# Bounding how many row scatters and row gathers the GpSimd queue keeps outstanding in the expert-routing phase

A Trainium2 kernel in raw Bass, reviewed for correctness before it was run.

## The reference

~~~python
import numpy as np
import jax
import jax.numpy as jnp
def _softmax(x, axis=-1):
    return jax.nn.softmax(x, axis=axis)
def _gelu(x):
    return jax.nn.gelu(x, approximate=True)
def _silu(x):
    return jax.nn.silu(x)
def _sigmoid(x):
    return jax.nn.sigmoid(x)
def _layernorm(x, axis=-1, eps=1e-05):
    m = jnp.mean(x, axis=axis, keepdims=True)
    v = jnp.var(x, axis=axis, keepdims=True)
    return (x - m) / jnp.sqrt(v + eps)
def _scatter_add(tgt, idx, src, axis=0):
    return tgt.at[idx].add(src)
def _segment_sum(src, seg, n):
    return jax.ops.segment_sum(src, seg, n)
kernel_name = 'mk_seq_postln_d1_jaxref_r8_ae1b4d'
def setup_inputs(seed: int=0):
    np.random.seed(seed)
    _w = jnp.asarray
    def _L0_attn_setup():
        import jax, jax.numpy as jnp
        import numpy as np
        D_MODEL = 256
        H = 16
        D_K = D_MODEL // H
        key = jax.random.key(seed)
        ks = jax.random.split(key, 9)
        b, n, d = (2, 256, D_MODEL)
        s = 1.0 / np.sqrt(d)
        return {'x': jax.random.normal(ks[0], (b, n, d), jnp.float32), 'Wq': jax.random.normal(ks[1], (d, d), jnp.float32) * s, 'bq': jax.random.normal(ks[2], (d,), jnp.float32) * 0.01, 'Wk': jax.random.normal(ks[3], (d, d), jnp.float32) * s, 'bk': jax.random.normal(ks[4], (d,), jnp.float32) * 0.01, 'Wv': jax.random.normal(ks[5], (d, d), jnp.float32) * s, 'bv': jax.random.normal(ks[6], (d,), jnp.float32) * 0.01, 'Wo': jax.random.normal(ks[7], (d, d), jnp.float32) * s, 'bo': jax.random.normal(ks[8], (d,), jnp.float32) * 0.01}
    _L0_attn_in = _L0_attn_setup()
    def _L0_ffn_setup():
        import jax, jax.numpy as jnp
        import numpy as np
        B, S, H = (1, 128, 256)
        F = 128
        E = 16
        K = 2
        NS = 1
        ROUTE_SCALE = 1.0
        key = jax.random.key(seed)
        ks = jax.random.split(key, 8)
        def w(k, shape, fan_in):
            return jax.random.normal(k, shape, jnp.float32) * fan_in ** (-0.5)
        return {'hidden_states': jax.random.normal(ks[0], (B, S, H), jnp.float32), 'gate_w': w(ks[1], (H, E), H), 'expert_bias': jnp.zeros((E,), jnp.float32), 'shared_gate_w': w(ks[2], (H, F * NS), H), 'shared_up_w': w(ks[3], (H, F * NS), H), 'shared_down_w': w(ks[4], (F * NS, H), F * NS), 'experts_gate_up': w(ks[5], (E, H, 2 * F), H), 'experts_down': w(ks[6], (E, F, H), F)}
    _L0_ffn_in = _L0_ffn_setup()
    _d = {'L0_attn_x': _L0_attn_in['x'], 'L0_attn_Wq': _L0_attn_in['Wq'], 'L0_attn_bq': _L0_attn_in['bq'], 'L0_attn_Wk': _L0_attn_in['Wk'], 'L0_attn_bk': _L0_attn_in['bk'], 'L0_attn_Wv': _L0_attn_in['Wv'], 'L0_attn_bv': _L0_attn_in['bv'], 'L0_attn_Wo': _L0_attn_in['Wo'], 'L0_attn_bo': _L0_attn_in['bo'], 'L0_ffn_gate_w': _L0_ffn_in['gate_w'], 'L0_ffn_expert_bias': _L0_ffn_in['expert_bias'], 'L0_ffn_shared_gate_w': _L0_ffn_in['shared_gate_w'], 'L0_ffn_shared_up_w': _L0_ffn_in['shared_up_w'], 'L0_ffn_shared_down_w': _L0_ffn_in['shared_down_w'], 'L0_ffn_experts_gate_up': _L0_ffn_in['experts_gate_up'], 'L0_ffn_experts_down': _L0_ffn_in['experts_down']}
    _x0 = _d['L0_attn_x']
    _d['L0_attn_x'] = jax.random.normal(jax.random.fold_in(jax.random.key(seed), 1), (4, 1024, 256), dtype=_x0.dtype)
    del _x0
    return _d
def reference(L0_attn_x, L0_attn_Wq, L0_attn_bq, L0_attn_Wk, L0_attn_bk, L0_attn_Wv, L0_attn_bv, L0_attn_Wo, L0_attn_bo, L0_ffn_gate_w, L0_ffn_expert_bias, L0_ffn_shared_gate_w, L0_ffn_shared_up_w, L0_ffn_shared_down_w, L0_ffn_experts_gate_up, L0_ffn_experts_down):
    def _L0_attn_ref(x, Wq, bq, Wk, bk, Wv, bv, Wo, bo):
        import jax, jax.numpy as jnp
        import numpy as np
        D_MODEL = 256
        H = 16
        D_K = D_MODEL // H
        b, n, d = x.shape
        h, dk = (H, D_K)
        def split_heads(t):
            return t.reshape(b, n, h, dk).transpose(0, 2, 1, 3)
        q = split_heads(x @ Wq + bq)
        k = split_heads(x @ Wk + bk)
        v = split_heads(x @ Wv + bv)
        scores = jnp.einsum('bhqd,bhkd->bhqk', q, k) / jnp.sqrt(jnp.float32(dk))
        causal = jnp.tril(jnp.ones((n, n), dtype=bool))
        scores = jnp.where(causal[None, None], scores, -jnp.inf)
        attn = jax.nn.softmax(scores, axis=-1)
        out = jnp.einsum('bhqk,bhkd->bhqd', attn, v)
        out = out.transpose(0, 2, 1, 3).reshape(b, n, d)
        return out @ Wo + bo
    def _L0_ffn_ref(hidden_states, gate_w, expert_bias, shared_gate_w, shared_up_w, shared_down_w, experts_gate_up, experts_down):
        import jax, jax.numpy as jnp
        import numpy as np
        B, S, H = (1, 128, 256)
        F = 128
        E = 16
        K = 2
        NS = 1
        ROUTE_SCALE = 1.0
        b, s, h = hidden_states.shape
        x = hidden_states.reshape(-1, h)
        T = x.shape[0]
        router_logits = (x @ gate_w).astype(jnp.float32)
        scores = jax.nn.sigmoid(router_logits)
        _, selected = jax.lax.top_k(scores + expert_bias[None, :], K)
        top_scores = jnp.take_along_axis(scores, selected, axis=1)
        top_scores = top_scores / (top_scores.sum(-1, keepdims=True) + 1e-20)
        top_scores = top_scores * ROUTE_SCALE
        shared = jax.nn.silu(x @ shared_gate_w) * (x @ shared_up_w) @ shared_down_w
        comb = jnp.zeros((T, E), jnp.float32).at[jnp.arange(T)[:, None], selected].add(top_scores)
        routed = jnp.zeros_like(x)
        for e in range(E):
            gu = x @ experts_gate_up[e]
            g, u = jnp.split(gu, 2, axis=-1)
            routed = routed + comb[:, e:e + 1] * (jax.nn.silu(g) * u @ experts_down[e])
        return (shared + routed).reshape(b, s, h)
    x = L0_attn_x
    x = _layernorm(x + _L0_attn_ref(x, L0_attn_Wq, L0_attn_bq, L0_attn_Wk, L0_attn_bk, L0_attn_Wv, L0_attn_bv, L0_attn_Wo, L0_attn_bo), axis=-1)
    x = _layernorm(x + _L0_ffn_ref(x, L0_ffn_gate_w, L0_ffn_expert_bias, L0_ffn_shared_gate_w, L0_ffn_shared_up_w, L0_ffn_shared_down_w, L0_ffn_experts_gate_up, L0_ffn_experts_down), axis=-1)
    return x
_drawn_inputs = setup_inputs
def setup_inputs(seed=0):
    import zlib
    import numpy as np
    out = dict(_drawn_inputs(seed))
    spreads = {'L0_ffn_expert_bias': (0.0, 0.1)}
    factors = {'L0_attn_bq': 8.0, 'L0_attn_bk': 8.0}
    for name, (base, spread) in spreads.items():
        noise = np.random.default_rng([zlib.crc32(name.encode()), seed]).standard_normal(out[name].shape)
        drawn = base * np.exp(spread * noise) if base else spread * noise
        out[name] = jnp.asarray(drawn.astype(out[name].dtype))
    for name, factor in factors.items():
        out[name] = (out[name] * factor).astype(out[name].dtype)
    return out
~~~

## The kernel before

This version passed the check below.

Parts that the change does not touch are left out, as marked.

~~~python
from contextlib import ExitStack
import numpy as np
import concourse.bass as bass
from concourse import mybir
F32 = mybir.dt.float32
BF16 = mybir.dt.bfloat16
I32 = mybir.dt.int32
U32 = mybir.dt.uint32
ALU = mybir.AluOpType
ACT = mybir.ActivationFunctionType
AX = mybir.AxisListType
CONSTANTS = 6
P = 128
B, N, D = 4, 1024, 256
H, DK = 16, 16
DC = D // P
GH = 4
GROUPS = H // GH
GW = GH * DK
STEPS = B * GROUPS
CH = 512
HALVES = N // CH
CT = CH // P
NT = N // P
TILES = B * NT
E, F, TOPK = 16, 128, 2
EPS = 1e-5
NEG = -1e30
PRODUCTS = [(0, 0), (0, 1), (1, 0), (0, 2), (2, 0), (1, 1)]
KS = len(PRODUCTS) * DK
KM = KS + 3
UNITS = [(qc, kt) for qc in range(HALVES) for kt in range(CT * (qc + 1))]
NU = len(UNITS)
DIAG = [u for u, (qc, kt) in enumerate(UNITS) if kt >= CT * qc]
PSLOTS = 3
MAXES = []
for qt in range(NT):
    for half in range(qt // CT + 1):
        w = min(CH, (qt + 1) * P - half * CH)
        heads = 4 if w == P else 2 if w == 2 * P else 1
        MAXES += [(qt, h, heads, half, w) for h in range(0, GH, heads)]
NM = len(MAXES)
NM0 = sum(m[0] < CT for m in MAXES)
STACKS = 3
RING = [4, 5, 7]
def unit_width(u):
    qc, kt = UNITS[u]
    return CH - max(0, P * (kt - CT * qc))
def attention_order():
    main = [("scores", 0, 0), ("scores", 0, 1), ("weigh", -1, 0)]
    for u in range(NU - 1):
        main += [("scores", u + 1, 0), ("scores", u + 1, 1), ("weigh", u, 0)]
    cost = [unit_width(u) * (2 if what == "weigh" else 1) for what, u, _ in main]
    pieces = [m[2] * m[4] + 60 for m in MAXES]
    order, n, done, spent = [], 0, 0, 0
    for item, c in zip(main, cost):
        order.append(item)
        if item == ("scores", 1, 1):
            order.append(("turn_max", 1, 0))
        if item == ("weigh", 1, 0):
            order.append(("turn_out", 1, 0))
        if item == ("weigh", 5, 0):
            order.append(("turn_out", 0, 0))
        done += c
        while n < NM and (spent + pieces[n] / 2) / sum(pieces) <= done / sum(cost):
            order.append(("max", n, 0))
            spent += pieces[n]
            n += 1
            if n == NM0 + TURN_AFTER:
                order.append(("turn_max", 0, 0))
    assert n == NM
    return order
TURN_AFTER = 3
ORDER = attention_order()
RING_USERS = [item for item in ORDER if item[0] in ("max", "turn_max", "turn_out")]
assert len(RING_USERS) % len(RING) == 0
def ring_bank(item):
    return RING[RING_USERS.index(item) % len(RING)]
def present(item, first, last):
    if last:
        return item in (("turn_max", 1, 0), ("turn_out", 1, 0), ("turn_out", 0, 0))
    return not (first and item == ("turn_out", 1, 0))
def ring_before(item, first, last, second=False):
    at = RING_USERS.index(item) - len(RING)
    while at >= 0:
        if present(RING_USERS[at], first, last):
            return RING_USERS[at], 0
        at -= len(RING)
    if first:
        return None, 0
    at += len(RING_USERS)
    while not present(RING_USERS[at], second, False):
        at -= len(RING)
    return RING_USERS[at], 1
EARLY = [("max", n) for n in range(NM)]
EARLY.insert(NM0 + TURN_AFTER, ("turn_max", 0))
EARLY_BANKS = [6, 7]
EARLY_CHUNKS = 3
def early_share(c, g):
    slot = (c - (2 * B - EARLY_CHUNKS)) * 6 + g
    if slot < 0:
        return []
    per = len(EARLY) / (6 * EARLY_CHUNKS)
    return list(range(round(slot * per), round((slot + 1) * per)))
SECTIONS = 2
CHUNKS = B * HALVES
SEC_CHUNKS = CHUNKS // SECTIONS
SEC_TILES = TILES // SECTIONS
SEC_BLOCKS = SEC_TILES * TOPK + E
SEC_PAIRS = SEC_BLOCKS // 2
SEC_ROWS = SEC_BLOCKS * P
PAIRS = SECTIONS * SEC_PAIRS
FILLS = 4
ZEROS = 1024
ZSLOTS = 5
def wait_count(eng, sem, value):
    if isinstance(value, int) and value <= 0:
        return
    eng.wait_ge(sem, value)
def wait_apart(eng, sem, value, waited):
    eng.wait_ge(sem, value)
    eng.sem_inc(waited, 1)
def staggered(eng, stages, count, base=0, turns=None, until=None, beside=None):
    lag = max(b for b, _ in stages)
    def turn(t, k2, r):
        for behind, stage in stages:
            if isinstance(t, int) and not base <= t - behind < base + count:
                continue
            stage(t - behind, k2 + (r - behind) // 2, (r - behind) % 2)
    low, high = turns or (base, base + count + lag)
    start = max(base + lag + 2, low)
    start += start % 2
    end = min(base + count, high, until or high) // 2 * 2
    if start >= end:
        start = end = high
    for t in range(low, start):
        turn(t, t // 2, t % 2)
    if start < end:
        with eng.Fori(start // 2, end // 2) as j:
            turn(2 * j, j, 0)
            turn(2 * j + 1, j, 1)
    for t in range(end, high):
        turn(t, t // 2, t % 2)
        if beside is not None:
            beside(t)
def build(nc, x, xT, Wq, bq, Wk, bk, Wv, bv, Wo, bo, gate_w, expert_bias, sg_w, su_w, sd_w, gu_w, down_w, out):
    with ExitStack() as ctx:
        def sb(name, shape, dt):
            return ctx.enter_context(nc.sbuf_tensor(name, shape, dt))
        def sem(name):
            return ctx.enter_context(nc.semaphore(name))
        def dram(name, shape, dt):
            return nc.dram_tensor(name, shape, dt, kind="Internal").ap()
        qk_parts = dram("qk_parts", (2, 3, B * D, N), BF16)
        y_sorted = [dram(f"y_sorted{g}", (SEC_ROWS, D), F32) for g in range(SECTIONS)]
        z_sorted = [dram(f"z_sorted{g}", (SEC_ROWS, D), F32) for g in range(SECTIONS)]
        ps = ctx.enter_context(nc.psum_tensor("ps", [P, 8, CH], F32))
        wqk = sb("wqk", [P, 2, DC, D], F32)
        wv = sb("wv", [P, DC, D], F32)
        wo = sb("wo", [P, DC, D], F32)
        bqk = sb("bqk", [P, 2, DC], F32)
        bv_all = sb("bv_all", [P, D], F32)
        bo_all = sb("bo_all", [P, D], F32)
        gate = sb("gate", [P, DC, E], F32)
        ebias = sb("ebias", [P, E], F32)
        wsg = sb("wsg", [P, DC, F], F32)
        wsu = sb("wsu", [P, DC, F], F32)
        wsd = sb("wsd", [P, D], F32)
        wgu = sb("wgu", [P, E, DC, 2 * F], F32)
        wdn = sb("wdn", [P, E, D], F32)
        ident = sb("ident", [P, P], F32)
        ident_b = sb("ident_b", [P, P], BF16)
        mask_b = sb("mask_b", [P, P], BF16)
        before_b = sb("before_b", [P, P], BF16)
        ones_b = sb("ones_b", [P, P], BF16)
        iota_e = sb("iota_e", [P, E], F32)
        iota_blk = sb("iota_blk", [P, SEC_BLOCKS], F32)
        minus_half = sb("minus_half", [P, CT], F32)
        v_all = sb("v_all", [P, STEPS, NT, GW], F32)
        y_all = v_all[:, :, :, :].rearrange("p a b c -> p (a b c)").rearrange("p (t d) -> p t d", d=D)
        a_all = sb("a_all", [P, STEPS, NT, GW], F32)
        sh_all = a_all[:, :, :, :].rearrange("p a b c -> p (a b c)").rearrange("p (t d) -> p t d", d=D)
        stacks = sb("stacks", [P, 2, 2, GH, N], BF16)
        yT_all = stacks[:, :, :, :, :].rearrange("p a b c d -> p (a b c d)").bitcast(F32) \
            .rearrange("p (c t) -> p c t", c=DC)
        work = sb("work", [P, 8192], F32)
        def piece(at, *dims):
            n = int(np.prod(dims))
            v = work[:, at:at + n]
            if len(dims) == 2:
                v = v.rearrange("p (a b) -> p a b", b=dims[1])
            if len(dims) == 3:
                v = v.rearrange("p (a b c) -> p a b c", b=dims[1], c=dims[2])
            return v
        wqk_loaded = [sem("wq_loaded"), sem("wk_loaded")]
        bqk_loaded = sem("bqk_loaded")
        wv_loaded = sem("wv_loaded")
        bv_loaded = sem("bv_loaded")
        const_ready = sem("const_ready")
        const_zeroed = sem("const_zeroed")
        dve_waited = sem("dve_waited")
        pool_waited = sem("pool_waited")
        third = wgu[:, :, :, :].rearrange("p e c n -> p (e c n)")[:, 0:2 * GH * N // 2].bitcast(BF16) \
            .rearrange("p (s h t) -> p s h t", s=2, h=GH)
        qs = [stacks[:, 0, 0], stacks[:, 1, 0], third[:, 0]]
        ks = [stacks[:, 0, 1], stacks[:, 1, 1], third[:, 1]]
        ones_ready = sem("ones_ready")
        vg_ready = sem("vg_ready")
        stack_loaded = [sem(f"stack_loaded{r}") for r in range(STACKS)]
        def load_stacks(sp, i, r):
            for n, (qp, kp) in enumerate(PRODUCTS):
                for s, (dst, part) in enumerate(((qs, qp), (ks, kp))):
                    sp.dma_start(dst[r][n * DK:(n + 1) * DK],
                                 qk_parts[s, part, bass.ds(i * GW, GW), :]
                                 .rearrange("(h d) t -> d h t", d=DK)).then_inc(stack_loaded[r], 16)
        held = ctx.enter_context(ExitStack())
        vg = [held.enter_context(nc.sbuf_tensor(f"vg{r}", [P, NT, GH, 32], F32)) for r in range(2)]
        vg.append(work[:, 6144:7168].rearrange("p (t h e) -> p t h e", t=NT, h=GH))
        oT = [held.enter_context(nc.sbuf_tensor(f"oT{r}", [P, CH], F32)) for r in range(2)]
        mT = [held.enter_context(nc.sbuf_tensor(f"mT{r}", [3 * GH, CH], BF16)) for r in range(2)]
        recip = held.enter_context(nc.sbuf_tensor("recip", [P, CT, GH], F32))
        m_neg = held.enter_context(nc.sbuf_tensor("m_neg", [P, NT, GH], F32))
        m_neg_late = held.enter_context(nc.sbuf_tensor("m_neg_late", [P, CT, GH], F32))
        m_rest = held.enter_context(nc.sbuf_tensor("m_rest", [P, NT, GH], F32))
        m_parts = held.enter_context(nc.sbuf_tensor("m_parts", [P, NT, 3, GH], BF16))
# ... lines 226 to 287 left out
        with ExitStack() as c1:
# ... lines 289 to 424 left out
            def _(pe):
# ... lines 426 to 438 left out
                def project(c, b, half):
                    pe.wait_ge(xt_loaded[half], 16 * b + 16)
                    for t in range(4):
                        if isinstance(c, int) and c == 0 and t % 2 == 0:
                            pe.wait_ge(wqk_loaded[t // 2], 16)
                        wait_count(pe, rest_ready[t], c)
# ... lines 445 to 450 left out
                    for i in range(2):
                        if isinstance(c, int) and c == 0 and i == 0:
                            pe.wait_ge(wv_loaded, 16)
                        wait_count(pe, v_copied[i], c)
# ... lines 455 to 464 left out
        with ExitStack() as c2:
            probs = piece(0, PSLOTS * GH, CH)
            zero = piece(7168, ZEROS)
            SCORE_BANK, OUT_BANK = 0, 6
# ... lines 469 to 532 left out
            def _(act):
# ... lines 534 to 546 left out
                def step(i, prev=True):
                    for u in range(NU):
                        exp(i, u)
                        if u == 0 and prev:
                            copy_out(i - 1, 1)
                        if u == CT:
# ... lines 553 to 590 left out
            def _(pe):
                def scores(i, r, u, pair):
                    qc, kt = UNITS[u]
                    off = CH - unit_width(u)
                    if pair == 0 and kt == 0:
                        pe.wait_ge(m_loaded[qc], 48 * i + 48)
                    wait_count(pe, exp_done, 2 * (NU * i + u) + pair - 1)
# ... lines 598 to 632 left out
                def step(i, k3, r, first=False, last=False, second=False):
                    pe.wait_ge(vg_ready, i + 1)
                    for item in ORDER:
                        what, n, pair = item
                        if item == ("max", 0, 0) and not last:
                            pe.wait_ge(stack_loaded[(r + 1) % STACKS], 192 * (k3 + (r + 1) // STACKS) + 192)
                        if what == "scores":
# ... lines 640 to 665 left out
        scores_all = sb("scores_all", [P, TILES, E], F32)
        chosen = sb("chosen", [P, TOPK, TILES], F32)
        weight = sb("weight", [P, TOPK, TILES], F32)
        row_of = sb("row_of", [P, TOPK, TILES], U32)
        block_expert = sb("block_expert", [P, SECTIONS * SEC_BLOCKS], U32)
        with ExitStack() as c3:
            def small(name, shape, dt=F32):
                return c3.enter_context(nc.sbuf_tensor(name, shape, dt))
# ... lines 674 to 686 left out
            TE = SEC_TILES * E
            def by_tile(words):
                return words.rearrange("p (t e) -> p t e", e=E)
            picks_at = wv[:, :, :].rearrange("p c n -> p (c n)")
            pick = [by_tile(picks_at[:, TE * j:TE * (j + 1)]) for j in range(TOPK)]
            at = SEC_BLOCKS * E
            sorting = small("sorting", [P, at + SEC_BLOCKS + (2 * TOPK + 1) * SEC_TILES])
            run = [by_tile(sorting[:, TE * j:TE * (j + 1)]) for j in range(2)]
            over = sorting[:, 0:at].rearrange("p (n e) -> p n e", e=E)
            before_blk = sorting[:, at:at + SEC_BLOCKS]
            at += SEC_BLOCKS
            row_f, top_s = [sorting[:, at + k * TOPK * SEC_TILES:at + (k + 1) * TOPK * SEC_TILES]
                            .rearrange("p (j t) -> p j t", j=TOPK) for k in range(2)]
            at += 2 * TOPK * SEC_TILES
            sum_s = sorting[:, at:at + SEC_TILES]
            cnt = [bv_all[:, E * j:E * (j + 1)] for j in range(8)]
            cnt_i = [bv_all[:, E * (8 + j):E * (9 + j)].bitcast(I32) for j in range(2)]
            pick_b = small("pick_b", [P, SEC_TILES, E], BF16)
            ys = [piece(512 * r, 2, D) for r in range(2)]
            ysT = [work[:, 1024 + 512 * r:1536 + 512 * r].rearrange("p (h k t) -> p h k t", h=DC, k=2)
# ... lines 707 to 710 left out
            zs = [piece(3584 + 512 * r, 2, D) for r in range(2)]
            zg = [piece(4608 + 512 * r, TOPK, D) for r in range(ZSLOTS)]
            acc = [yT[r][:, :, :].rearrange("p c t -> p (c t)").rearrange("p (t d) -> p t d", d=D) for r in range(2)]
            acc.append(piece(7168, CT, D))
            moments2 = [small(f"second_moments{r}", [P, CT, 2]) for r in range(2)]
            stats2 = small("second_stats", [P, CT, 6])
            rstd2 = [small(f"second_rstd{r}", [P, CT]) for r in range(2)]
            wgu_loaded = sem("wgu_loaded")
            x_loaded = [sem(f"x_loaded{r}") for r in range(2)]
            xb_ready = sem("xb_ready")
            attn_ready = sem("attn_ready")
            aT_ready = sem("aT_ready")
            aT_copied = sem("aT_copied")
            wo_ready = sem("wo_ready")
            res_ready = sem("res_ready")
            stats_ready = sem("stats_ready")
            moments_ready = sem("moments_ready")
            rstd_step = sem("rstd_step")
            rstd_ready = sem("rstd_ready")
            y_ready = sem("y_ready")
            y_saved = sem("y_saved")
            yT_saved = sem("yT_saved")
            yT_ready = sem("yT_ready")
            yT_copied = sem("yT_copied")
            logit_ready = sem("logit_ready")
            enl_ready = sem("enl_ready")
            route_step = sem("route_step")
            picked = sem("picked")
            counted = sem("counted")
            counts_used = sem("counts_used")
            chain = sem("chain")
            rows_ready = sem("rows_ready")
            blocks_ready = sem("blocks_ready")
            scattered = [sem(f"scattered{g}") for g in range(SECTIONS)]
            gate_ready = sem("gate_ready")
            up_ready = sem("up_ready")
            gact_ready = sem("gact_ready")
            hid_ready = sem("hid_ready")
            down_ready = sem("down_ready")
            shared_done = sem("shared_done")
            ys_loaded = [sem(f"ys_loaded{r}") for r in range(2)]
            z_stored = [sem(f"z_stored{r}") for r in range(2)]
            ysT_ready = sem("ysT_ready")
            ysT_copied = sem("ysT_copied")
            gu_ready = sem("gu_ready")
            gx_ready = sem("gx_ready")
            hx_ready = sem("hx_ready")
            hxT_ready = sem("hxT_ready")
            hxT_copied = sem("hxT_copied")
            z_ready = sem("z_ready")
            z_copied = sem("z_copied")
            gathered = [sem(f"gathered{r}") for r in range(ZSLOTS)]
            first_added = sem("first_added")
            both_added = sem("both_added")
            stats2_ready = sem("stats2_ready")
            moments2_ready = sem("moments2_ready")
            rstd2_step = sem("rstd2_step")
            rstd2_ready = sem("rstd2_ready")
            out_ready = sem("out_ready")
            out_stored = [sem(f"out_stored{c}") for c in range(CHUNKS)]
            x_v = x.rearrange("b (t p) d -> p (b t) d", p=P)
            o_v = out.rearrange("b (t p) d -> p (b t) d", p=P)
            RS = 4 + 2 * CT
            y_rows = [y_sorted[g].rearrange("(n p) d -> p n d", p=P) for g in range(SECTIONS)]
            z_rows = [z_sorted[g].rearrange("(n p) d -> p n d", p=P) for g in range(SECTIONS)]
            LAST_FROM = SEC_PAIRS + 5
            COUNT_BANK = 7
            NORM_BEHIND = CT + 2
            blk = c3.enter_context(nc.Block())
            @blk.sync
            def _(sp):
                def load_x(c, b, r):
                    wait_count(sp, res_ready, c - 1)
                    sp.dma_start(xr[r], x_v[:, bass.ds(c * CT, CT), :]).then_inc(x_loaded[r], 16)
                staggered(sp, [(0, load_x)], CHUNKS, turns=(0, 2))
                sp.dma_start(wgu[:, :, :, :].rearrange("p e c n -> p (e c) n"),
                             gu_w.rearrange("e (c p) n -> p (e c) n", p=P)).then_inc(wgu_loaded, 16)
                staggered(sp, [(0, load_x)], CHUNKS, turns=(2, CHUNKS))
                for g in range(SECTIONS):
                    def load_rows(n, k2, r):
                        wait_count(sp, ysT_ready, n - 1)
                        sp.dma_start(ys[r], y_rows[g][:, bass.ds(2 * n - g * SEC_BLOCKS, 2), :])\
                            .then_inc(ys_loaded[r], 16)
                    sp.wait_ge(scattered[g], 16 * TOPK * SEC_TILES)
                    staggered(sp, [(0, load_rows)], SEC_PAIRS, base=g * SEC_PAIRS)
                for c in range(SEC_CHUNKS, CHUNKS):
                    sp.wait_ge(out_ready, c + 1)
                    sp.dma_start(o_v[:, c * CT:(c + 1) * CT, :], acc[c % len(acc)]).then_inc(out_stored[c], 16)
                for c in range(CHUNKS):
                    sp.wait_ge(out_stored[c], 16)
            @blk.gpsimd
            def _(pool):
                def add_bias(c, b, r):
                    pool.wait_ge(x_loaded[r], 16 * b + 16)
                    pool.tensor_tensor(xr[r], xr[r], bo_all[:, :].unsqueeze(1).broadcast_to((P, CT, D)),
                                       ALU.add).then_inc(xb_ready, 1)
                def deviation(c, b, r):
                    wait_apart(pool, moments_ready, CT * c + CT, pool_waited)
                    pool.tensor_scalar(rstd[r][:, :], moments[r][:, :, 1], EPS, None, ALU.add).then_inc(rstd_step, 1)
                    pool.wait_ge(rstd_step, c + 1)
                    pool.tensor_tensor(rstd[r][:, :], rstd[r][:, :], minus_half[:, :], ALU.pow)\
                        .then_inc(rstd_ready, 1)
                def scatter(t):
                    g = t // SEC_TILES
                    for j in range(TOPK):
                        pool.indirect_dma_start(
                            out=y_sorted[g], out_offset=bass.IndirectOffsetOnAxis(ap=row_of[:, j, t:t + 1], axis=0),
                            in_=y_all[:, t, :], in_offset=None).then_inc(scattered[g], 16)
                def gather(u):
                    wait_count(pool, both_added, u - ZSLOTS + 1)
                    for j in range(TOPK):
                        pool.indirect_dma_start(
                            out=zg[u % ZSLOTS][:, j, :], out_offset=None, in_=z_sorted[u // SEC_TILES],
                            in_offset=bass.IndirectOffsetOnAxis(ap=row_of[:, j, u:u + 1], axis=0))\
                            .then_inc(gathered[u % ZSLOTS], 16)
                def second_deviation(c):
                    r = c % 2
                    pool.wait_ge(moments2_ready, CT * c + CT)
                    pool.tensor_scalar(rstd2[r][:, :], moments2[r][:, :, 1], EPS, None, ALU.add)\
                        .then_inc(rstd2_step, 1)
                    pool.wait_ge(rstd2_step, c + 1)
                    pool.tensor_tensor(rstd2[r][:, :], rstd2[r][:, :], minus_half[:, :], ALU.pow)\
                        .then_inc(rstd2_ready, 1)
                def store(c):
                    pool.wait_ge(out_ready, c + 1)
                    pool.dma_start(o_v[:, c * CT:(c + 1) * CT, :], acc[c % len(acc)]).then_inc(out_stored[c], 16)
                staggered(pool, [(0, add_bias), (1, deviation)], CHUNKS)
                for g in range(SECTIONS):
                    pool.wait_ge(rows_ready, g + 1)
                    for t in range(g * SEC_TILES, (g + 1) * SEC_TILES):
                        scatter(t)
                for g in range(SECTIONS):
                    for r in range(2):
                        pool.wait_ge(z_stored[r], 16 * (g + 1) * SEC_PAIRS // 2)
                    first = g * SEC_CHUNKS
                    for u in range(g * SEC_TILES, (g + 1) * SEC_TILES):
                        gather(u)
                        c = u // CT - 1
                        if c >= first and u % CT == 1:
                            second_deviation(c)
                            if g == 0 and c - 2 >= first:
                                store(c - 2)
                    last = first + SEC_CHUNKS - 1
                    second_deviation(last)
                    if g == 0:
                        for c in range(last - 2, last + 1):
                            store(c)
            @blk.scalar
            def _(act):
                def gather_heads(c, b, r):
                    wait_count(act, aT_ready, c - 1)
                    act.activation(attn[r].rearrange("p t (g e) -> p t g e", g=GROUPS),
                                   a_all[:, bass.ds(b * GROUPS, GROUPS), r * CT:(r + 1) * CT, :]
                                   .rearrange("p g t e -> p t g e"), ACT.Copy).then_inc(attn_ready, 1)
                def copy_attn(c, b, r):
                    act.wait_ge(aT_ready, c + 1)
                    wait_count(act, wo_ready, 2 * c - 2)
                    act.activation(attnT[r], ps[:, 0:2, :], ACT.Copy).then_inc(aT_copied, 1)
                def save_y(c, b, r):
                    act.wait_ge(y_ready, c + 1)
                    act.activation(y_all[:, bass.ds(c * CT, CT), :], res[r], ACT.Copy).then_inc(y_saved, 1)
                def copy_y(c, b, r):
                    act.wait_ge(yT_ready, c + 1)
                    wait_count(act, logit_ready, c - 1)
                    act.activation(yT[r][:, :, :], ps[:, 4:6, :], ACT.Copy).then_inc(yT_copied, 1)
                    act.wait_ge(yT_copied, c + 1)
                    act.activation(yT_all[:, :, bass.ds(c * CH, CH)], yT[r][:, :, :], ACT.Copy).then_inc(yT_saved, 1)
                def exp(c, b, r):
                    act.wait_ge(logit_ready, c + 1)
                    wait_count(act, route_step, RS * (c - 1) + 1)
                    act.activation(enl[:, :, :], ps[:, 6, 0:CT * E].rearrange("p (t e) -> p t e", e=E), ACT.Exp,
                                   scale=-1.0).then_inc(enl_ready, 1)
                def gate(c, b, r):
                    act.wait_ge(gate_ready, c + 1)
                    wait_count(act, down_ready, 2 * (c - 1))
                    act.activation(gact[r], ps[:, 4 * r, :], ACT.Silu).then_inc(gact_ready, 1)
                def turned(n, k2, r):
                    act.wait_ge(ysT_ready, n + 1)
                    wait_count(act, gu_ready, n - 1)
                    act.activation(ysT[r].rearrange("p h k t -> p (h k t)"), ps[:, r, :], ACT.Copy)\
                        .then_inc(ysT_copied, 1)
                def silu(n, k2, r):
                    act.wait_ge(gu_ready, n + 1)
                    wait_count(act, hx_ready, n - 1)
                    act.activation(gx[r], ps[:, 2 + r, :].rearrange("p (k c) -> p k c", k=2)[:, :, 0:F], ACT.Silu)\
                        .then_inc(gx_ready, 1)
                def result(g):
                    def stage(n, k2, r):
                        act.wait_ge(z_ready, n + 1)
                        wait_count(act, z_stored[r], 16 * k2)
                        act.activation(zs[r], ps[:, 6 + r, :].rearrange("p (k d) -> p k d", k=2), ACT.Copy)\
                            .then_inc(z_copied, 1)
                        act.wait_ge(z_copied, n + 1)
                        act.dma_start(z_rows[g][:, bass.ds(2 * n - g * SEC_BLOCKS, 2), :], zs[r])\
                            .then_inc(z_stored[r], 16)
                    return stage
                def chunk_turns(low, high):
                    staggered(act, [(0, gather_heads), (0, copy_attn), (2, save_y), (2, copy_y), (3, exp)], CHUNKS,
                              turns=(low, high))
                chunk_turns(0, CHUNKS + 1)
                gate(0, 0, 0)
                save_y(CHUNKS - 1, B - 1, 1)
                copy_y(CHUNKS - 1, B - 1, 1)
                gate(1, 0, 1)
                exp(CHUNKS - 2, B - 1, 0)
                exp(CHUNKS - 1, B - 1, 1)
                staggered(act, [(0, gate)], CHUNKS, turns=(2, CHUNKS))
                act.wait_ge(wgu_loaded, 16)
                for g in range(SECTIONS):
                    staggered(act, [(0, turned), (1, silu), (3, result(g))], PAIRS,
                              turns=(g * (SEC_PAIRS + 3), (g + 1) * SEC_PAIRS + 3))
                for r in range(2):
                    act.wait_ge(z_stored[r], 16 * PAIRS // 2)
            @blk.vector
            def _(dve):
                def residual(c, b, r):
                    wait_count(dve, yT_ready, c - 1)
# ... lines 928 to 947 left out
                def route(c, b, r):
# ... lines 949 to 963 left out
                    dve.wait_ge(route_step, RS * c + 3 + 2 * CT)
                    dve.tensor_copy(chosen[:, :, tiles].rearrange("p j t -> p t j"), top_at[:, :, 0:TOPK])\
                        .then_inc(route_step, 1)
                links = [0]
# ... lines 968 to 971 left out
                def tiles_of(g):
                    return slice(g * SEC_TILES, (g + 1) * SEC_TILES)
                def pick_experts(g):
                    dve.wait_ge(route_step, RS * SEC_CHUNKS * (g + 1))
                    for j in range(TOPK):
                        link(dve.tensor_tensor(pick[j], iota_e[:, :].unsqueeze(1).broadcast_to((P, SEC_TILES, E)),
                                               chosen[:, j, tiles_of(g)].unsqueeze(2).broadcast_to((P, SEC_TILES, E)),
                                               ALU.is_equal))
                    dve.tensor_tensor(pick_b[:, :, :], pick[0], pick[1], ALU.add).then_inc(picked, 1)
                def weights(g):
                    prod = run[0]
                    for j in range(TOPK):
                        link(dve.tensor_tensor(prod, pick[j], scores_all[:, tiles_of(g), :], ALU.mult))
                        link(dve.tensor_reduce(top_s[:, j, :], prod, AX.X, ALU.add))
# ... lines 986 to 988 left out
                    link(dve.tensor_tensor(weight[:, :, tiles_of(g)], top_s,
                                           sum_s.unsqueeze(1).broadcast_to((P, TOPK, SEC_TILES)), ALU.mult))
                def expert_ends(g):
                    dve.wait_ge(counted, g + 1)
                    link(dve.tensor_copy(run[0], ps[:, COUNT_BANK, SEC_TILES * E:].rearrange("p (t e) -> p t e", e=E)))
                    at, s = 0, 1
                    while s < SEC_TILES:
                        dve.tensor_copy(run[1 - at][:, 0:s, :], run[at][:, 0:s, :]).then_inc(chain, 1)
                        links[0] += 1
                        link(dve.tensor_tensor(run[1 - at][:, s:SEC_TILES, :], run[at][:, s:SEC_TILES, :],
                                               run[at][:, 0:SEC_TILES - s, :], ALU.add))
                        at, s = 1 - at, 2 * s
                    assert at == 0
                    total = run[at][:, SEC_TILES - 1, :]
                    link(dve.tensor_scalar(cnt_i[0], total, float(P - 1), None, ALU.add))
                    link(dve.tensor_scalar(cnt_i[1], cnt_i[0], P.bit_length() - 1, None, ALU.arith_shift_right))
# ... lines 1005 to 1015 left out
                def rows(g, up_to, first):
# ... lines 1017 to 1020 left out
                    dve.wait_ge(counts_used, g + 1)
                    link(dve.tensor_tensor(base, base, first.unsqueeze(1).broadcast_to((P, SEC_TILES, E)), ALU.add))
                    for j in range(TOPK):
                        link(dve.tensor_tensor(prod, pick[j], base, ALU.mult))
                        link(dve.tensor_reduce(row_f[:, j, :], prod, AX.X, ALU.add))
# ... lines 1026 to 1056 left out
                def combine(u):
                    c, t = u // CT, u % CT
                    z, a = zg[u % ZSLOTS], acc[c % len(acc)]
                    dve.wait_ge(gathered[u % ZSLOTS], 16 * TOPK * (u // ZSLOTS + 1))
                    if t == 0 and c >= len(acc):
                        dve.wait_ge(out_stored[c - len(acc)], 16)
                    dve.scalar_tensor_tensor(a[:, t, :], z[:, 0, :], weight[:, 0, u:u + 1], sh_all[:, u, :],
# ... lines 1064 to 1080 left out
                def last_stage(t):
                    if 0 <= t - LAST_FROM < SEC_TILES:
                        combine(t - LAST_FROM)
                    if 0 <= t - LAST_FROM - NORM_BEHIND < SEC_TILES:
                        second_norm(t - LAST_FROM - NORM_BEHIND)
                def chunk_turns(low, high):
# ... lines 1087 to 1118 left out
                staggered(dve, [(0, hidden), (1, hidden_turned)], PAIRS, until=LAST_FROM // 2 * 2, beside=last_stage)
                for t in range(PAIRS + 1, LAST_FROM + NORM_BEHIND + SEC_TILES):
                    last_stage(t)
                for u in range(SEC_TILES, TILES):
                    combine(u)
                    if u % CT == 1 and u > SEC_TILES + CT:
                        for v in range(u - 1 - CT, u - 1):
                            second_norm(v)
# ... lines 1127 to 1129 left out
            def _(pe):
# ... lines 1131 to 1164 left out
                def count_picks(g):
                    pe.wait_ge(picked, g + 1)
                    pb = pick_b[:, :, :].rearrange("p t e -> p (t e)")
                    pe.matmul(ps[:, COUNT_BANK, 0:SEC_TILES * E], before_b[:, :], pb, start=True, stop=True)
                    pe.matmul(ps[:, COUNT_BANK, SEC_TILES * E:], ones_b[:, :], pb, start=True, stop=True)\
                        .then_inc(counted, 1)
                def shared_gate_up(c, b, r):
# ... lines 1172 to 1253 left out
_INS = ["x", "xT", "Wq", "bq", "Wk", "bk", "Wv", "bv", "Wo", "bo", "gate_w", "expert_bias", "sg_w", "su_w", "sd_w",
        "gu_w", "down_w"]
def kernel(**inputs):
# ... lines 1257 to 1270 left out
    for name in _INS:
        a = _np.ascontiguousarray(given[name])
        arrays[f"in_{name}"] = a
        args.append(nc.dram_tensor(f"in_{name}", a.shape, _mybir.dt.from_np(a.dtype), kind="ExternalInput").ap())
    args.append(nc.dram_tensor("out_0", (B, N, D), _mybir.dt.float32, kind="ExternalOutput").ap())
# ... lines 1276 to 1279 left out
~~~

## The change

The routed-expert phase issues 32 indirect scatters per section, then two indirect gathers per token tile, all from the GpSimd queue. The change keeps only a few of these outstanding, so that their descriptors do not pile up on that queue. Each scatter first waits on its section's completion semaphore, lagging by `IN_FLIGHT = 2` transfers. The second gather of each tile first waits until the previous tile's gathers have landed.

~~~diff
--- before.py
+++ after.py
@@ -112,8 +112,9 @@
 PAIRS = SECTIONS * SEC_PAIRS
 FILLS = 4
 ZEROS = 1024
 ZSLOTS = 5
+IN_FLIGHT = 2
 def wait_count(eng, sem, value):
     if isinstance(value, int) and value <= 0:
         return
     eng.wait_ge(sem, value)
@@ -812,14 +813,17 @@
                         .then_inc(rstd_ready, 1)
                 def scatter(t):
                     g = t // SEC_TILES
                     for j in range(TOPK):
+                        wait_count(pool, scattered[g], 16 * ((t - g * SEC_TILES) * TOPK + j + 1 - IN_FLIGHT))
                         pool.indirect_dma_start(
                             out=y_sorted[g], out_offset=bass.IndirectOffsetOnAxis(ap=row_of[:, j, t:t + 1], axis=0),
                             in_=y_all[:, t, :], in_offset=None).then_inc(scattered[g], 16)
                 def gather(u):
                     wait_count(pool, both_added, u - ZSLOTS + 1)
                     for j in range(TOPK):
+                        if j == 1 and u > 0:
+                            pool.wait_ge(gathered[(u - 1) % ZSLOTS], 16 * TOPK * ((u - 1) // ZSLOTS + 1))
                         pool.indirect_dma_start(
                             out=zg[u % ZSLOTS][:, j, :], out_offset=None, in_=z_sorted[u // SEC_TILES],
                             in_offset=bass.IndirectOffsetOnAxis(ap=row_of[:, j, u:u + 1], axis=0))\
                             .then_inc(gathered[u % ZSLOTS], 16)
~~~

## The check

The check is the build for the chip, then a run in the instruction-level simulator with its race detector on. The run must end, and the outputs must be finite and agree with the reference within bounds. The ways it can end:

A. it passes
B. a data race: two accesses to the same memory (SBUF, PSUM or DRAM) that nothing orders, a PSUM bank conflict among them
C. a semaphore race: a wait that different increments can meet, or an increment or clear that is not ordered with a wait and can change what the wait sees
D. deadlock or hang: instructions wait on each other for ever, whether the build finds the cycle, the simulator stops, or the run times out
E. NaN or inf turns up in an output or on the way
F. wrong values: finite, but they differ from the reference by more than the check allows
G. a read of memory that was never written or still holds another tile's data, or an access out of bounds
H. the build refuses the kernel: no space, an operand or instruction that the hardware rules do not allow, or a check of the builder such as low-precision accumulation
I. the chip stops the program with an error

## The review, before the run

Only the GpSimd program changes. No buffer, address, dtype or arithmetic is altered, so the risk lies in the new waits: whether they can be met, and whether the increments that meet them are determined.

**Scatter wait, counts.** `SEC_TILES` is 16 and `TOPK` is 2, so each section issues 32 scatters, all with `.then_inc(scattered[g], 16)`. Number them n = 2·(t − 16g) + j. The new line waits for `scattered[g]` ≥ 16·(n − 1).
- For n = 0 and n = 1 the value is −16 and 0, which `wait_count` skips.
- For n = 2 it is 16, and for n = 31 it is 480.
- Before transfer n is issued, n transfers are already out and can raise the semaphore to 16·n. The value is always reachable, so there is no deadlock.

**Scatter wait, which increments meet it.** At n = 2, transfers 0 and 1 are both out on the same semaphore, and nothing has waited for either. The wait for 16 can be met by transfer 0 alone, by transfer 1 alone, or by a mixture of their per-engine increments.

The Trainium skill's DMA page says that every SWDGE transfer posts sixteen separate increments from sixteen engines. It also says that two in-flight DMAs sharing a semaphore let an intermediate threshold pass before the earlier one has landed. Being on the same queue does not order their completion.

The same holds at n = 3: the threshold is 32, with up to 48 available from transfers 0, 1 and 2. It recurs for every n up to 31, in both sections. Because the earlier wait was ambiguous, it does not establish that transfer 0 finished, so the uncertainty carries forward.

No data depends on these waits, since they are only a throttle. The numbers would come out right, but a check on semaphores still sees a wait that different increments can satisfy.

**How the rest of the kernel avoids this.** The visible DMA waits use one semaphore per slot and wait for everything issued on it: `x_loaded[r]`, `z_stored[r]`, `gathered[u % ZSLOTS]`, and one `out_stored{c}` per chunk. The old use of `scattered[g]` was one wait by SP for the full `16 * TOPK * SEC_TILES` = 512, which is unambiguous. The new lagged wait is the only visible one that stops short of what has been issued.

**Gather wait.** It names `gathered[(u - 1) % ZSLOTS]` and 32·((u − 1)//5 + 1).
- At u = 16 this is slot 0 with value 128. Tiles 0, 5, 10 and 15 used that slot, giving 4·32 = 128, which is everything issued on it.
- The next user of that slot is tile 20, issued later. The transfer just issued for j = 0 is on another slot.
- The wait is therefore exact and safe. Up to three gathers can be out for a moment, which is harmless.

**Slot reuse.** `wait_count(pool, both_added, u - ZSLOTS + 1)` is unchanged, so DVE has finished with `zg[u % 5]` before it is refilled.

**Deadlock.** The new waits depend only on transfers already issued by the same queue. The order of `second_deviation`, `store` and the `z_stored` waits is kept, so no cycle appears.

**Data ordering.** SP still waits for all 512 before `load_rows`, so `y_sorted` is complete when read. Gathers still follow the full `z_stored` counts. DVE's `combine` still waits for both gathers of its tile.

**Build.** `t`, `u` and `j` are Python integers, and `IN_FLIGHT` is a module constant. No space or new operand form is involved. NaN, wrong values and unwritten reads have no new source.

The least trusted place is `wait_count(pool, scattered[g], 16 * (... + 1 - IN_FLIGHT))`. It is safe only if the detector treats transfers from one queue as completing in order.

Chances: A 0.28, B 0.02, C 0.65, D 0.02, E 0.005, F 0.01, G 0.005, H 0.005, I 0.005.

Forecast: C.

## The result

The version failed with a semaphore race.

~~~text
SemaphoreRace: Pool (I-4990) waits for semaphore $184 scattered0 >= 16, which can be met by Pool (I-4984) (incremented it to 16) and also by Pool (I-4987) (incremented it to 32): on hardware the wait may pass after either.
~~~

## The repair

A later version passed the same check. Against the failing version:

~~~diff
--- before.py
+++ after.py
@@ -107,19 +107,18 @@
 SEC_CHUNKS = CHUNKS // SECTIONS
 SEC_TILES = TILES // SECTIONS
 SEC_BLOCKS = SEC_TILES * TOPK + E
 SEC_PAIRS = SEC_BLOCKS // 2
 SEC_ROWS = SEC_BLOCKS * P
 PAIRS = SECTIONS * SEC_PAIRS
 FILLS = 4
 ZEROS = 1024
 ZSLOTS = 5
-IN_FLIGHT = 2
 def wait_count(eng, sem, value):
     if isinstance(value, int) and value <= 0:
         return
     eng.wait_ge(sem, value)
 def wait_apart(eng, sem, value, waited):
     eng.wait_ge(sem, value)
     eng.sem_inc(waited, 1)
 def staggered(eng, stages, count, base=0, turns=None, until=None, beside=None):
     lag = max(b for b, _ in stages)
@@ -736,19 +735,19 @@
             logit_ready = sem("logit_ready")
             enl_ready = sem("enl_ready")
             route_step = sem("route_step")
             picked = sem("picked")
             counted = sem("counted")
             counts_used = sem("counts_used")
             chain = sem("chain")
             rows_ready = sem("rows_ready")
             blocks_ready = sem("blocks_ready")
-            scattered = [sem(f"scattered{g}") for g in range(SECTIONS)]
+            scattered = [[sem(f"scattered{g}{j}") for j in range(TOPK)] for g in range(SECTIONS)]
             gate_ready = sem("gate_ready")
             up_ready = sem("up_ready")
             gact_ready = sem("gact_ready")
             hid_ready = sem("hid_ready")
             down_ready = sem("down_ready")
             shared_done = sem("shared_done")
             ys_loaded = [sem(f"ys_loaded{r}") for r in range(2)]
             z_stored = [sem(f"z_stored{r}") for r in range(2)]
             ysT_ready = sem("ysT_ready")
@@ -786,19 +785,20 @@
                 staggered(sp, [(0, load_x)], CHUNKS, turns=(0, 2))
                 sp.dma_start(wgu[:, :, :, :].rearrange("p e c n -> p (e c) n"),
                              gu_w.rearrange("e (c p) n -> p (e c) n", p=P)).then_inc(wgu_loaded, 16)
                 staggered(sp, [(0, load_x)], CHUNKS, turns=(2, CHUNKS))
                 for g in range(SECTIONS):
                     def load_rows(n, k2, r):
                         wait_count(sp, ysT_ready, n - 1)
                         sp.dma_start(ys[r], y_rows[g][:, bass.ds(2 * n - g * SEC_BLOCKS, 2), :])\
                             .then_inc(ys_loaded[r], 16)
-                    sp.wait_ge(scattered[g], 16 * TOPK * SEC_TILES)
+                    for j in range(TOPK):
+                        sp.wait_ge(scattered[g][j], 16 * SEC_TILES)
                     staggered(sp, [(0, load_rows)], SEC_PAIRS, base=g * SEC_PAIRS)
                 for c in range(SEC_CHUNKS, CHUNKS):
                     sp.wait_ge(out_ready, c + 1)
                     sp.dma_start(o_v[:, c * CT:(c + 1) * CT, :], acc[c % len(acc)]).then_inc(out_stored[c], 16)
                 for c in range(CHUNKS):
                     sp.wait_ge(out_stored[c], 16)
             @blk.gpsimd
             def _(pool):
                 def add_bias(c, b, r):
@@ -808,22 +808,22 @@
                 def deviation(c, b, r):
                     wait_apart(pool, moments_ready, CT * c + CT, pool_waited)
                     pool.tensor_scalar(rstd[r][:, :], moments[r][:, :, 1], EPS, None, ALU.add).then_inc(rstd_step, 1)
                     pool.wait_ge(rstd_step, c + 1)
                     pool.tensor_tensor(rstd[r][:, :], rstd[r][:, :], minus_half[:, :], ALU.pow)\
                         .then_inc(rstd_ready, 1)
                 def scatter(t):
                     g = t // SEC_TILES
                     for j in range(TOPK):
-                        wait_count(pool, scattered[g], 16 * ((t - g * SEC_TILES) * TOPK + j + 1 - IN_FLIGHT))
+                        wait_count(pool, scattered[g][j], 16 * (t - g * SEC_TILES))
                         pool.indirect_dma_start(
                             out=y_sorted[g], out_offset=bass.IndirectOffsetOnAxis(ap=row_of[:, j, t:t + 1], axis=0),
-                            in_=y_all[:, t, :], in_offset=None).then_inc(scattered[g], 16)
+                            in_=y_all[:, t, :], in_offset=None).then_inc(scattered[g][j], 16)
                 def gather(u):
                     wait_count(pool, both_added, u - ZSLOTS + 1)
                     for j in range(TOPK):
                         if j == 1 and u > 0:
                             pool.wait_ge(gathered[(u - 1) % ZSLOTS], 16 * TOPK * ((u - 1) // ZSLOTS + 1))
                         pool.indirect_dma_start(
                             out=zg[u % ZSLOTS][:, j, :], out_offset=None, in_=z_sorted[u // SEC_TILES],
                             in_offset=bass.IndirectOffsetOnAxis(ap=row_of[:, j, u:u + 1], axis=0))\
                             .then_inc(gathered[u % ZSLOTS], 16)
~~~

## Which parts matter

Each of these was run through the same check:

- the repair without its part at lines 116 to 116 (from `IN_FLIGHT = 2`) of the failing version: passed the check

## Why

The fault is the new line in `scatter(t)`: `wait_count(pool, scattered[g], 16 * ((t - g * SEC_TILES) * TOPK + j + 1 - IN_FLIGHT))`. It works together with the single semaphore per section that every scatter raises by `.then_inc(scattered[g], 16)`.

Number the scatters of section 0 as n = 2·t + j. With `IN_FLIGHT = 2` the line waits for 16·(n − 1).
- For n = 0 and n = 1 the values are −16 and 0. `wait_count` skips both, so two scatters go out with no wait between them.
- For n = 2 (t = 1, j = 0) the value is 16. This is the only trip of section 0 that waits for 16, so it is the wait in the message.
- Only the scatters of t = 0, with j = 0 and j = 1, have been issued by then. They are the increments to 16 and to 32 that the message names.

The author's threshold is meant to say that scatter 0 has landed, but scatter 1 can supply the same 16. Nothing orders the completion of the two transfers. The Trainium skill's DMA page states that transfers through one queue may finish out of order. It also states that a threshold on a semaphore shared by transfers in flight can pass before the earlier one has landed. The checker therefore reports a wait that either increment can meet.

By the same arithmetic, every later trip to n = 31, in both sections, waits for one transfer fewer than it has issued. The message shows only the first case; the others were not reported.

The repair gives each section one semaphore per `j`: `scattered = [[sem(f"scattered{g}{j}") for j in range(TOPK)] for g in range(SECTIONS)]`. Each scatter increments `scattered[g][j]`, and the wait becomes `wait_count(pool, scattered[g][j], 16 * (t - g * SEC_TILES))`.

On local trip i, exactly i transfers have been issued on that semaphore, and the wait asks for 16·i, which is all of them. No other increment can meet it. This cures the fault rather than silencing the check: at most one transfer per semaphore is outstanding, so at most two scatters of one section are in flight, which is the bound `IN_FLIGHT = 2` was meant to give.

The old line did not strictly give that bound. It required only that no more than 16 increments be missing, and those could be spread over several unfinished transfers.

The change in the SP program follows from the split. It now waits for `16 * SEC_TILES` = 256 on each of two semaphores, which together stand for the former 512. It keeps `load_rows` behind all 32 scatters.

Removing `IN_FLIGHT = 2` has nothing to do with the cure. The repair without that part passed, because the constant is then unused. The gather wait on `gathered[(u - 1) % ZSLOTS]` was added by the same change, stands unaltered in the repair, and passed.

Two smaller remedies fit the evidence. Dropping the scatter wait returns that part to the version that passed before the change. Setting `IN_FLIGHT = 1` would make each wait ask for everything issued, at the price of one scatter at a time (not run). The evidence does not show whether either would suit the chip better, or whether any throttle is needed there.

## On a chip

The DMA skill page says such a wait can pass on trn2 before the earlier transfer has landed, so the throttle would be looser than intended. By the code no data rests on it, because SP still waits for all 512 before reading `y_sorted`, so wrong numbers are not expected. Whether the looser bound could overfill the Pool queue's descriptors is shown by nothing above.

## The review in hindsight

The review was right. The deciding step was to set the threshold against what is outstanding: "At n = 2, transfers 0 and 1 are both out on the same semaphore, and nothing has waited for either." That names the wait and the two increments the tool later reported. It also separated whether the count can be reached, which rules out a deadlock at that wait, from which transfers can supply it.

It cleared the gather wait with numbers at u = 16, and the repaired version kept that wait and passed.

Two supporting sentences are too broad. The review says the other visible DMA waits "wait for everything issued on it" and lists `z_stored[r]`, and it calls the new lagged wait "the only visible one that stops short of what has been issued". Pool's wait for section 0 asks for 16·24/2 = 192 on each slot, and ACT may already have issued section 1 stores on that semaphore. That wait is sound for another reason: ACT's `wait_count(act, z_stored[r], 16 * k2)` makes each store wait for the previous one on its slot, so only the twelfth store can bring the count to 192. The property to look for is that only one set of increments can bring the count to the threshold. Ordering successive increments is one way to get it, and asking for everything that can have been issued is another. The forecast does not depend on this.

## What to carry to other kernels

When a change adds a lagged wait to limit DMAs in flight, count the transfers already issued on that semaphore at each trip. If the threshold is below sixteen times that count and nothing ordered the earlier transfers, different completions can meet it, even from one queue. Give each in-flight slot its own semaphore, and check that each wait asks for everything issued on it, or that successive increments of it are ordered. A threshold that can always be reached rules out a hang at that wait but does not show which transfer has finished.
